# A change to a kernel

A Trainium2 kernel in raw Bass. Each change is traced through the code before it is run; then its result is given, and at the end why.

## The inputs

From the reference program:

~~~python
kernel_name = 'mk_conv_attn_hybrid_d2_conv_nchw128_r4_257eec'
~~~

The reference program's inputs, by name, type and shape:

~~~text
x: float32 [8, 32, 16, 16]
L0_conv_lin1_w: float32 [32, 32]
L0_conv_lin1_b: float32 [32]
L0_conv_dw_w: float32 [32, 1, 3, 3]
L0_conv_dw_b: float32 [32]
L0_conv_fc_in_w: float32 [32, 32]
L0_conv_mam_in_w: float32 [2, 32, 65]
L0_conv_mam_conv_w: float32 [2, 48, 4]
L0_conv_mam_conv_b: float32 [2, 48]
L0_conv_mam_dt_bias: float32 [2, 1]
L0_conv_mam_A_log: float32 [2, 1]
L0_conv_mam_D: float32 [2, 1]
L0_conv_mam_norm_w: float32 [2, 16]
L0_conv_mam_out_w: float32 [2, 16, 32]
L0_conv_fc_out_w: float32 [32, 32]
L0_conv_bn_g: float32 [32]
L0_conv_bn_b: float32 [32]
L0_conv_conv4_w: float32 [32, 32]
L0_conv_conv4_b: float32 [32]
L1_attn_W_Q: float32 [32, 32]
L1_attn_W_K: float32 [32, 32]
L1_attn_W_V: float32 [32, 32]
L1_ffn_router_w: float32 [32, 8]
L1_ffn_router_b: float32 [8]
L1_ffn_expert_w: float32 [8, 32, 32]
L1_ffn_expert_b: float32 [8, 32]
~~~

## The kernel

This version passes the check below. Parts that the changes do not touch are left out, as marked.

~~~python
from contextlib import ExitStack
import concourse.bass as bass
from concourse import mybir
F32 = mybir.dt.float32
BF16 = mybir.dt.bfloat16
ALU = mybir.AluOpType
ACT = mybir.ActivationFunctionType
AX_X = mybir.AxisListType.X
P = 128
B, C, H, W = 8, 32, 16, 16
L = H * W
BQ = P // C
BH = B // BQ
Q = 128
NC = L // Q
NBLK = BH * NC
N = BH * L
DIRS = 2
DI = 16
TAPS1 = 4
# ... lines 21 to 32 stand in the diff
           ("bn_avg", 128), ("bn_g", 1), ("bn_b", 1), ("conv4", 128), ("conv4_b", 1),
           ("centre", 128), ("mean32", 128), ("wq_t", 128), ("wk_t", 128), ("wv", 128),
           ("causal", 384)],
    "pd": [("router", 32), ("router_b", 128), ("experts", 256), ("experts_b", 128), ("rank", 128)],
}
def columns(pack):
    at, out = 0, {}
    for name, width in PACKS[pack]:
# ... lines 41 to 47 stand in the diff
            return ctx.enter_context(nc.sbuf_tensor(name, shape, dt))
        def sem(name):
            return ctx.enter_context(nc.semaphore(name))
        packs = {}
# ... lines 52 to 66 stand in the diff
        fold_w = sb("fold_w", [P, TAPS1, BQ, C])
        dt_w = sb("dt_w", [P, DIRS, BQ])
        pre = sb("pre", [P, 4, BH, L])
        tap3 = sb("tap3", [P, PAD, BH, L])
        s1 = sb("s1", [P, DIRS, BH, L])
        s2 = sb("s2", [P, DIRS, BH, L])
        cbd = sb("cbd", [P, DIRS, NBLK, BQ, Q])
        dt_raw = sb("dt_raw", [P, 32])
        dt_neg = sb("dt_neg", [P, 32])
        dt_exp = sb("dt_exp", [P, 32])
        dt_log = sb("dt_log", [P, 32])
        dt = sb("dt", [P, 32])
        dt_dir = sb("dt_dir", [P, DIRS, NBLK * BQ])
        neg_a = sb("neg_a", [P, 32])
        a_tok = sb("a_tok", [P, 32])
        da = sb("da", [P, 32])
        pfx = sb("pfx", [P, DIRS, BH, BQ, C])
        data1 = sb("data1", [P, DIRS, BQ * Q])
        lmat = sb("lmat", [P, 8, BQ * Q])
# ... lines 86 to 119 left out
        nmax = sb("nmax", [P, B, 2])
        prob = mmat[:, :, :, :].rearrange("p g q t -> p (g q t)")[:, 0:B * 384].rearrange("p (b t) -> p b t", b=B)
        probt = cbd[:, :, :, :, :].rearrange("p d k q t -> p (d k q t)")[:, 0:B * 384].rearrange("p (b t) -> p b t", b=B)
        den = sb("den", [P, B, NC])
        rden = sb("rden", [P, B, NC])
# ... lines 125 to 132 left out
        rank1 = sb("rank1", [P, BH, NC * BQ, E])
        best1 = sb("best1", [P, BH, NC * BQ])
        pick1 = sb("pick1", [P, BH, NC * BQ, E])
        rest = sb("rest", [P, BH, NC * BQ, E])
        top2 = sb("top2", [P, BH, NC * BQ])
        diff = sb("diff", [P, BH, NC * BQ])
        is2 = sb("is2", [P, BH, NC * BQ, E])
        rank2 = sb("rank2", [P, BH, NC * BQ, E])
        best2 = sb("best2", [P, BH, NC * BQ])
        pick2 = sb("pick2", [P, BH, NC * BQ, E])
        p2 = sb("p2", [P, BH, NC * BQ])
        psum2 = sb("psum2", [P, BH, NC * BQ])
        w1 = sb("w1", [P, BH, NC * BQ])
        w2 = sb("w2", [P, BH, NC * BQ])
        wsec = sb("wsec", [P, BH, NC * BQ, E])
        wfirst = sb("wfirst", [P, BH, NC * BQ, E])
        wtok = sb("wtok", [P, BH, NC * BQ, E])
        wtt = sb("wtt", [NC * BQ * E, BH, P])
        mix = lmat[:, :, :].rearrange("p g c -> p (g c)").rearrange("p (k e q c) -> p k e q c", k=NBLK, q=BQ, e=E)
# ... lines 152 to 159 stand in the diff
            "s1t_done dtbx_ready wbx_ready h_done h_copied y_done yd_ready yg_ready ysq_ready yms_done "
            "yln_ready yrs_ready yn_ready fold_done out_w_ready mq_ready o_done o_copied bn_stats_done "
            "bn_step bn_avg_done bn_var_ready bn_log bn_rs bn_scale_ready bn_shift_ready conv4_w_ready "
            "shift_done bias_ready conv4_done halved gate_ready x1_ready cen_done cen_ready csq_ready "
            "var_done l1_ready l1r_ready h1_ready q_done q_ready v_done v_copied bf_ready s_done nmax_ready "
            "prob_ready pt_done pt_copied o_att_done rden_ready normed_prob t2_ready cen2_done cen2_ready "
            "c2sq_ready var2_done l2_ready l2r_ready h2_ready router_done top1_ready is1_ready rank1_ready "
            "best1_ready pick1_ready rest_ready top2_ready diff_ready is2_ready rank2_ready best2_ready "
            "p2_ready psum2_ready w1_ready w2_ready wfirst_ready pick2_ready wsec_ready w_ready wt_done "
            "wt_copied e_done mix_ready summed last_summed mixed fin_ready".split())
        S = {n: sem(n) for n in names}
        block = ctx.enter_context(nc.Block())
        def blk_of(d, bh, step):
            return NC * bh + (step if d == 0 else NC - 1 - step)
        groups = [(d, bh, step) for d in range(DIRS) for bh in range(BH) for step in range(NC)]
        DT, CUM, HC, PB = 0, 32, 64, 192
        small = bank[7]
        dt_ps = small[:, DT:DT + 32]
        cum_ps = small[:, CUM:CUM + 32].rearrange("p (d g) -> p d g", d=DIRS)
        h_ps = small[:, HC:HC + DIRS * BH * C].rearrange("p (d b c) -> p d b c", d=DIRS, b=BH)
        pb_ps = small[:, PB:PB + BH * Q].rearrange("p (b q) -> p b q", b=BH)
        proj_bank = [bank[2], bank[3], bank[4], bank[5]]
        t_bank = bank[6]
        unit_bank = [bank[5], bank[4]]
# ... lines 184 to 194 stand in the diff
            return ap.rearrange("p (k q) -> p k q", q=Q)
        def half(ap, bh):
            return ap[:, L * bh:L * bh + L]
        def back(ap):
            n = ap.shape[-1]
            return ap[:, n - 1::-1] if len(ap.shape) == 2 else ap[:, :, n - 1::-1]
        def spread(ap, shape):
            names = "p a b"[:2 * len(ap.shape) - 1]
            parts = names.split()
# ... lines 204 to 224 stand in the diff
                    .then_inc(S["data1_ready"], 1)
            for q in range(BQ):
                pool.tensor_scalar(data1[:, 1, Q * q:Q * q + Q], packs["rev"], 1.0, None, ALU.mult)\
                    .then_inc(S["data1_ready"], 1)
            for s in range(1, TAPS1):
                pool.wait_ge(S["centred"], 3)
                pool.wait_ge(S["tap3_ready"], s)
                if s > 1:
                    pool.wait_ge(S["tapped3"], s - 1)
                pool.tensor_tensor(pre[:, 3, :, 0:L - s], tap3[:, s - 1, :, s:L], pre[:, 3, :, 0:L - s], ALU.add)\
                    .then_inc(S["tapped3"], 1)
            pool.wait_ge(S["pc_in"], 16)
            pool.tensor_scalar(idb[:, :], packs["ident"], 1.0, None, ALU.mult).then_inc(S["bf_ready"], 1)
            pool.tensor_scalar(caus[:, :], packs["causal"], 1.0, None, ALU.mult).then_inc(S["bf_ready"], 1)
            pool.wait_ge(S["x_in"], 16)
            pool.tensor_scalar(b_half[:, :], packs["conv4_b"], 0.5, None, ALU.mult).then_inc(S["halved"], 1)
            pool.tensor_scalar(x_half[:, :], x4[:, :], 0.5, None, ALU.mult).then_inc(S["halved"], 1)
            for k in range(NC):
                pool.wait_ge(S["mix_ready"], BQ)
                pool.tensor_tensor(mix[:, k, 0:E // 2, :, :], mix[:, k, 0:E // 2, :, :], mix[:, k, E // 2:E, :, :], ALU.add)\
                    .then_inc(S["summed"], 1)
# ... lines 246 to 265 stand in the diff
            act.activation(neg_a[:, :], packs["a_log"], ACT.Exp).then_inc(S["neg_a_ready"], 1)
            def centre_tap(n):
                act.wait_ge(S["proj_done"], PROJ_ORDER.index(n) + 1)
                act.activation(pre[:, n, :, :], proj_bank[n][:, :].rearrange("p (b l) -> p b l", b=BH), ACT.Copy,
                               scale=packs["tap_col"][:, TAPS1 * n + PAD:TAPS1 * n + TAPS1])\
                   .then_inc(S["centred"], 1)
            def other_taps(n):
                for s in range(1, TAPS1):
                    col = TAPS1 * n + PAD - s
                    act.activation(tap3[:, s - 1, :, :], proj_bank[n][:, :].rearrange("p (b l) -> p b l", b=BH),
                                   ACT.Copy, scale=packs["tap_col"][:, col:col + 1]).then_inc(S["tap3_ready"], 1)
            act.wait_ge(S["dt_step"], 2)
            act.activation(dt_exp[:, :], dt_neg[:, :], ACT.Exp).then_inc(S["dt_exp_done"], 1)
            act.wait_ge(S["dt_exp_done"], 1)
            act.activation(dt_log[:, :], dt_exp[:, :], ACT.Ln, bias=1.0).then_inc(S["dt_log_done"], 1)
            act.wait_ge(S["a_ready"], 1)
            act.activation(da[:, :], a_tok[:, :], ACT.Exp).then_inc(S["da_ready"], 1)
            centre_tap(0)
            centre_tap(2)
            act.wait_ge(S["cum_done"], 2)
            for d in range(DIRS):
                for bh in range(BH):
                    k = blk_of(d, bh, 1)
                    act.activation(pfx[:, d, bh, :, :], spread(cum_ps[:, d, BQ * k:BQ * k + BQ], [P, BQ, C]),
                                   ACT.Exp).then_inc(S["pfx_ready"], 1)
            act.preload_act_table(ACT.Silu)
            def silu(n):
                d, g = n // 2, n % 2
                if n == FOLDED:
                    act.wait_ge(S["proj_done"], PROJ_ORDER.index(n) + 1)
                    src = proj_bank[n][:, :].rearrange("p (b l) -> p b l", b=BH)
                else:
                    if n == 3:
                        act.wait_ge(S["tapped3"], PAD)
                    else:
                        act.wait_ge(S["tapped"], PAD * (n // 2 + 1))
                    src = pre[:, n, :, :]
                act.activation((s1, s2)[g][:, d, :, :], src, ACT.Silu, bias=packs["conv_b"][:, n:n + 1])\
# ... lines 304 to 310 stand in the diff
                                       ACT.Copy).then_inc(S["cbd_act"], 1)
            def state_copy(d, bh):
                act.wait_ge(S["h_done"], BH * d + bh + 1)
                act.activation(hst[:, d, bh, :], h_ps[:, d, bh, :], ACT.Copy).then_inc(S["h_copied"], 1)
            silu(0)
            silu(1)
            centre_tap(3)
            other_taps(3)
            silu(2)
            state_copy(0, 0)
            state_copy(0, 1)
            silu(3)
            act.preload_act_table_set("natural_log_exp_and_others")
            def square(u):
                d, bh = u // BH, u % BH
                act.wait_ge(S["yg_ready"], u + 1)
                act.activation(ysq[:, d, bh, :], yg[:, d, bh, :], ACT.Square).then_inc(S["ysq_ready"], 1)
            def rms(u):
                d, bh = u // BH, u % BH
                act.wait_ge(S["yms_done"], u + 1)
                act.activation(yln[:, d, bh, :], half(unit_bank[u % 2], 1), ACT.Ln, bias=eps[:, :]).then_inc(S["yln_ready"], 1)
                act.wait_ge(S["yln_ready"], u + 1)
                act.activation(yrs[:, d, bh, :], yln[:, d, bh, :], ACT.Exp, scale=-0.5).then_inc(S["yrs_ready"], 1)
            act.wait_ge(S["eps_ready"], 1)
# ... lines 335 to 344 left out
            for bh in range(BH):
                act.wait_ge(S["bn_stats_done"], bh + 1)
                act.activation(osb[:, bh, :], bank[bh][:, 0:L], ACT.Copy).then_inc(S["o_copied"], 1)
            act.wait_ge(S["bn_var_ready"], 1)
            act.activation(bn_v[:, 1:2], bn_v[:, 0:1], ACT.Ln, scale=-1.0, bias=eps[:, :]).then_inc(S["bn_log"], 1)
# ... lines 350 to 353 left out
            for bh in range(BH):
                act.wait_ge(S["conv4_done"], bh + 1)
                act.activation(gate[:, bh, :], bank[2 + bh][:, 0:L], ACT.Tanh, bias=bn_v[:, 5:6], scale=0.5)\
# ... lines 357 to 361 left out
            for bh in range(BH):
                act.wait_ge(S["var_done"], bh + 1)
                act.activation(l1[:, bh, :], bank[6 + bh][:, 0:L], ACT.Ln, bias=eps[:, :]).then_inc(S["l1_ready"], 1)
                act.wait_ge(S["l1_ready"], bh + 1)
                act.activation(l1r[:, bh, :], l1[:, bh, :], ACT.Exp, scale=-0.5).then_inc(S["l1r_ready"], 1)
            def probabilities(b):
                act.wait_ge(S["nmax_ready"], 2 * b + 2)
                sc = bank[3 + b % 3]
                act.activation(prob[:, b, 0:Q], sc[:, 0:Q], ACT.Exp, bias=nmax[:, b, 0:1],
                               accum_out=den[:, b, 0:1]).then_inc(S["prob_ready"], 1)
                act.activation(prob[:, b, Q:3 * Q], sc[:, Q:3 * Q], ACT.Exp, bias=nmax[:, b, 1:2],
                               accum_out=den[:, b, 1:2])\
                   .then_inc(S["prob_ready"], 1)
            def turned(b):
                act.wait_ge(S["pt_done"], b + 1)
                act.activation(probt[:, b, :], bank[6 + b % 2][:, 0:384], ACT.Copy).then_inc(S["pt_copied"], 1)
# ... lines 378 to 380 left out
            def ln2_root(bh):
                act.wait_ge(S["var2_done"], bh + 1)
                act.activation(l2[:, bh, :], bank[1 + bh][:, 0:L], ACT.Ln, bias=eps[:, :]).then_inc(S["l2_ready"], 1)
# ... lines 384 to 388 left out
            def w_copy(bh):
                act.wait_ge(S["wt_done"], bh + 1)
                act.activation(wtt[:, bh, :], wt_bank[bh][0:NC * BQ * E, 0:Q], ACT.Copy)\
                   .then_inc(S["wt_copied"], 1)
            def store_copy(k):
                act.wait_ge(S["mixed"], k + 1)
                act.activation(fin[:, k * Q:(k + 1) * Q], bank[k % 2 * 7][:, 0:Q], ACT.Copy)\
# ... lines 396 to 398 left out
            for b in range(2, B):
                probabilities(b)
                turned(b - 2)
            ln2_square(0)
            turned(6)
            turned(7)
            ln2_root(0)
            ln2_square(1)
            ln2_root(1)
            second_exp(0)
            w_copy(0)
            second_exp(1)
            store_copy(0)
            store_copy(1)
            w_copy(1)
            store_copy(2)
            store_copy(3)
        @block.tensor
        def _(pe):
            def keep_warm(n, scratch=7):
                for _ in range(n):
# ... lines 420 to 441 stand in the diff
                          packs["fc_out"][0:C, :], start=True, stop=True)
            pe.matmul(bank[6][:, 2 * P:3 * P], packs["wq_t"][0:C, :], packs["wk_t"][0:C, :],
                      start=True, stop=True).then_inc(S["fold_done"], 1)
            keep_warm(5, 7)
            pe.wait_ge(S["dt_w_ready"], 1)
            for bh in range(BH):
                pe.wait_ge(S["silu_done"], bh + 1)
                for c in range(NC):
                    k = NC * bh + c
                    mm = pe.matmul(dt_ps[:, 8 * k:8 * k + 8], o4[:, bh, PAD + Q * c:PAD + Q * c + Q],
                                   dt_w[:, :, :], start=True, stop=True)
            mm.then_inc(S["dt_done"], 1)
            def project(n):
                pe.wait_ge(S["proj_w_ready"], 1)
                pe.wait_ge(S["wc_copied"], 1)
                pe.matmul(proj_bank[n][:, :], proj_w[:, n, :, :], o4[:, :, PAD:PAD + L],
                          start=True, stop=True).then_inc(S["proj_done"], 1)
            def project_folded():
                pe.wait_ge(S["fold_w_ready"], 1)
                for k in range(TAPS1):
                    at = k if FOLDED < 2 else 2 * PAD - k
                    mm = pe.matmul(proj_bank[FOLDED][:, :], fold_w[:, k, :, :], o4[:, :, at:at + L],
                                   start=(k == 0), stop=(k == TAPS1 - 1))
                mm.then_inc(S["proj_done"], 1)
            def decay_sums():
                pe.wait_ge(S["a_ready"], 1)
                for d in range(DIRS):
                    pe.matmul(cum_ps[:, d, :], packs["tri"][:, P * d:P * d + P],
                              a_tok[:, :].rearrange("p (k d q) -> p d k q", d=DIRS, q=BQ)[:, d, :, :],
                              start=True, stop=True).then_inc(S["cum_done"], 1)
            def transposed(d):
                pe.wait_ge(S["s1_ready"], d + 1)
                if d == 0:
                    pe.wait_ge(S["out_w_ready"], DIRS)
                    pe.wait_ge(S["mq_ready"], 1)
                else:
                    pe.wait_ge(S["dtbx_ready"], 1)
                    pe.wait_ge(S["wbx_ready"], BH)
                for k in range(NBLK):
                    mm = pe.transpose(t_bank[:, Q * k:Q * k + Q], s1[:, d, k // NC, Q * (k % NC):Q * (k % NC) + Q],
                                      packs["ident"])
                mm.then_inc(S["s1t_done"], 1)
            def decays(i):
                d, bh, step = groups[i]
# ... lines 486 to 492 stand in the diff
                    col = 8 * k + 4 * d + q
                    mm = pe.transpose(dab_bank[i % 2][:, Q * q:Q * q + Q],
                                      da[:, col:col + 1].to_broadcast([P, P]),
                                      packs["ident"] if d == 0 else packs["rev"])
                mm.then_inc(S["dab_done"], 1)
            def products(i):
                d, bh, step = groups[i]
                k = blk_of(d, bh, step)
                pe.wait_ge(S["s1_ready"], d + 1)
                pe.wait_ge(S["cbd_dve"], len(CBD_DVE) * (d + 1))
                pe.wait_ge(S["cbd_act"], len(CBD_ACT) * (d + 1))
                if i < 2:
                    pe.wait_ge(S["tapped"], PAD)
                    pe.wait_ge(S["s2_ready"], 1)
                else:
                    pe.wait_ge(S["m_ready"], i - 1)
                c = cbd[:, d, k, :, :]
                pe.matmul(g_bank[i % 2][:, :], s1[:, d, bh, Q * (k % NC):Q * (k % NC) + Q],
                          c if d == 0 else back(c), start=True, stop=True).then_inc(S["g_done"], 1)
            def prefix_rows(d):
# ... lines 513 to 516 left out
                for bh in range(BH):
                    mm = pe.transpose(pb_ps[:, bh, :], pfx[:, d, bh, :, :].rearrange("p q c -> p (q c)"),
                                      packs["ident"])
                mm.then_inc(S["pfxb_done"], 1)
            def states(d, bh):
# ... lines 522 to 527 left out
                for q in range(BQ):
                    mm = pe.matmul(h_ps[C * q:C * q + C, d, bh, :], dtbx[:, d, k, q, :], wbx[:, d, bh, q, :],
                                   start=True, stop=True)
                mm.then_inc(S["h_done"], 1)
            def outputs(i):
                d, bh, step = groups[i]
                k = blk_of(d, bh, step)
                if i == 0:
                    pe.wait_ge(S["tap3_ready"], PAD)
                elif i == 2:
                    pe.wait_ge(S["tapped"], PAD * 2)
# ... lines 539 to 545 left out
                for q in range(BQ):
                    y = unit_bank[i // 2 % 2][C * q:C * q + C, Q * (k % NC):Q * (k % NC) + Q]
                    m = mmat[:, i, q, :]
                    mm = pe.matmul(y, dtbx[:, d, k, q, :], m if d == 0 else back(m), start=True, stop=(step == 0))
                    if step == 1:
                        r = slice(C * q, C * q + DI)
                        mm = pe.matmul(y, hst[r, d, bh, :], cpfx[r, d, bh, :], start=False, stop=True)
                mm.then_inc(S["y_done"], 1)
            def mean_squares(u):
                d, bh = u // BH, u % BH
                pe.wait_ge(S["ysq_ready"], u + 1)
                pe.matmul(half(unit_bank[u % 2], 1), packs["mean16"], ysq[:, d, bh, :], start=True, stop=True)\
# ... lines 558 to 598 left out
            def mixer_out(d, bh):
# ... lines 600 to 602 left out
                mm = pe.matmul(bank[bh][:, 0:L], out_w[:, d, :], yn[:, d, bh, :], start=(d == 0), stop=(d == 1))
                if d == 1:
                    mm.then_inc(S["o_done"], 1)
# ... lines 606 to 636 left out
            def values(bh):
                pe.wait_ge(S["h1_ready"], bh + 1)
                for c in range(NC):
                    mm = pe.matmul(bank[6 + bh][:, Q * c:Q * c + Q], h1[:, bh, Q * c:Q * c + Q], packs["wv"],
                                   start=True, stop=True)
                mm.then_inc(S["v_done"], 1)
# ... lines 643 to 658 left out
            def turn(b):
# ... lines 660 to 664 left out
                for k in range(3):
                    mm = pe.transpose(bank[6 + b % 2][:, Q * k:Q * k + Q], prob[:, b, Q * k:Q * k + Q], packs["ident"])
                mm.then_inc(S["pt_done"], 1)
# ... lines 668 to 686 left out
            def route_bias(bh):
                pe.wait_ge(S["pd_in"], 16)
                pe.wait_ge(S["ones_ready"], 1)
# ... lines 690 to 692 left out
            def route(bh):
                pe.wait_ge(S["h2_ready"], bh + 1)
                for c in range(NC):
                    mm = pe.matmul(bank[1 + bh][:, BQ * E * c:BQ * E * (c + 1)], h2[:, bh, Q * c:Q * c + Q],
                                   packs["router"], start=False, stop=(c == NC - 1))
                mm.then_inc(S["router_done"], 1)
            def experts(j):
# ... lines 700 to 702 left out
                if j == 0:
                    pe.wait_ge(S["pt_copied"], B)
                if j >= 4:
                    pe.wait_ge(S["mix_ready"], j - 3)
                for i in range(2):
                    mm = pe.matmul(e_bank[q][:, 256 * i:256 * i + 256], h2[r, bh, Q * i:Q * i + Q],
                                   packs["experts"][r, :], start=True, stop=True)
                mm.then_inc(S["e_done"], 1)
            def weights_turned(bh):
                pe.wait_ge(S["w_ready"], bh + 1)
                pe.transpose(wt_bank[bh][0:NC * BQ * E, 0:Q], wtok[:, bh, :, :], packs["ident"])\
                  .then_inc(S["wt_done"], 1)
            def mixed(k):
# ... lines 716 to 724 left out
                pe.matmul(o, packs["ident"], t2[:, bh, Q * (k % NC):Q * (k % NC) + Q], start=False, stop=False)
# ... lines 726 to 733 left out
                for e in range(terms):
                    mm = pe.matmul(o, mix[:, k, e, :, :], packs["ident"], start=False, stop=(e == terms - 1))
                mm.then_inc(S["mixed"], 1)
# ... lines 737 to 741 left out
            for b in range(1, B):
# ... lines 743 to 762 left out
            experts(0)
            experts(1)
            route_bias(1)
            experts(2)
            route(1)
            experts(3)
            keep_warm(4, 0)
            weights_turned(0)
            experts(4)
            experts(5)
            experts(6)
            experts(7)
            mixed(0)
            mixed(1)
            weights_turned(1)
            mixed(2)
            mixed(3)
        @block.vector
        def _(dve):
# ... lines 782 to 811 stand in the diff
                              mask_q.to_broadcast([P, DIRS, BQ]), ALU.mult).then_inc(S["dt_w_ready"], 1)
            dve.tensor_tensor(proj_w[:, :, :, :],
                              wc[:, 0:128].rearrange("p (n o c) -> p n o c", n=4, o=1).to_broadcast([P, 4, BQ, C]),
                              packs["mask4"].rearrange("p (n q c) -> p n q c", n=1, c=1).to_broadcast([P, 4, BQ, C]),
                              ALU.mult).then_inc(S["proj_w_ready"], 1)
            dve.wait_ge(S["fold_done"], 1)
            dve.wait_ge(S["pc_in"], 16)
            for d in range(DIRS):
                dve.scalar_tensor_tensor(out_w[:, d, :], bank[6][:, P * d:P * d + P], packs["norm_w"][:, d:d + 1],
                                         packs["mask"], ALU.mult, ALU.mult).then_inc(S["out_w_ready"], 1)
# ... lines 822 to 827 stand in the diff
            dve.wait_ge(S["proj_w_ready"], 1)
            dve.tensor_tensor(fold_w[:, :, :, :],
                              proj_w[:, FOLDED:FOLDED + 1, :, :].to_broadcast([P, TAPS1, BQ, C]),
                              packs["taps"].rearrange("p (k o c) -> p k o c", o=1, c=C).to_broadcast([P, TAPS1, BQ, C]),
                              ALU.mult).then_inc(S["fold_w_ready"], 1)
            dve.wait_ge(S["dt_log_done"], 1)
            dve.scalar_tensor_tensor(dt[:, :], dt_raw[:, :], 0.0, dt_log[:, :], ALU.max, ALU.add)\
               .then_inc(S["dt_ready"], 1)
            dve.wait_ge(S["dt_ready"], 1)
            dve.wait_ge(S["neg_a_ready"], 1)
            dve.scalar_tensor_tensor(a_tok[:, :], dt[:, :], -1.0, neg_a[:, :], ALU.mult, ALU.mult)\
               .then_inc(S["a_ready"], 1)
            dve.tensor_copy(dt_dir[:, :, :].rearrange("p d (k q) -> p k d q", q=BQ),
                            dt[:, :].rearrange("p (k d q) -> p k d q", d=DIRS, q=BQ)).then_inc(S["dt_dir_ready"], 1)
            dve.wait_ge(S["da_ready"], 1)
            dve.tensor_tensor(da[:, :], da[:, :], packs["keep_da"], ALU.mult).then_inc(S["da_masked"], 1)
            def tap(n, s):
                if s == 1:
                    dve.wait_ge(S["centred"], n // 2 + 1)
                else:
                    dve.wait_ge(S["tapped"], PAD * (n // 2) + s - 1)
                src = proj_bank[n][:, :].rearrange("p (b l) -> p b l", b=BH)
                to, of = (slice(s, L), slice(0, L - s)) if n < 2 else (slice(0, L - s), slice(s, L))
                col = TAPS1 * n + PAD - s
                dve.scalar_tensor_tensor(pre[:, n, :, to], src[:, :, of], packs["tap_col"][:, col:col + 1],
# ... lines 853 to 859 stand in the diff
                       .then_inc(S["cbd_dve"], 1)
            def scan(i):
                d = groups[i][0]
                dve.wait_ge(S["dab_done"], i + 1)
                if i == 0 or i == 4:
                    dve.wait_ge(S["data1_ready"], BQ * (d + 1))
                dve.tensor_tensor_scan(lmat[:, i, :], dab_bank[i % 2][:, :], data1[:, d, :], 0.0,
                                       ALU.mult, ALU.add).then_inc(S["scanned"], 1)
            def times(i):
                dve.wait_ge(S["g_done"], i + 1)
                dve.wait_ge(S["scanned"], i + 1)
                dve.tensor_tensor(mmat[:, i, :, :], g_bank[i % 2][:, :].rearrange("p (q t) -> p q t", q=BQ),
                                  lmat[:, i, :].rearrange("p (q t) -> p q t", q=BQ), ALU.mult)\
                   .then_inc(S["m_ready"], 1)
            def weigh(d):
                dve.wait_ge(S["s1t_done"], d + 1)
                dve.wait_ge(S["dt_dir_ready"], 1)
                dve.tensor_tensor(dtbx[:, d, :, :, :].rearrange("p k q c -> p (k q) c"),
                                  t_bank[:, :].rearrange("p (k c) -> p k c", c=C),
# ... lines 879 to 893 left out
            def gated(u):
                d, bh = u // BH, u % BH
                dve.wait_ge(S["y_done"], 2 * (u + 1))
                dve.scalar_tensor_tensor(yd[:, d, bh, :], s1[:, d, bh, :], packs["skip_d"][:, d:d + 1],
                                         half(unit_bank[u % 2], 0), ALU.mult, ALU.add).then_inc(S["yd_ready"], 1)
# ... lines 899 to 952 left out
            dve.scalar_tensor_tensor(bn_mv[:, 1:2], bn_mv[:, 0:1], bn_mv[:, 0:1], bn_mv[:, 1:2], ALU.mult, ALU.add)\
# ... lines 954 to 967 left out
            dve.scalar_tensor_tensor(bn_v[:, 5:6], bank[7][:, 2:3], -0.5, b_half[:, :], ALU.mult, ALU.add)\
               .then_inc(S["bias_ready"], 1)
            dve.wait_ge(S["halved"], 2)
            for bh in range(BH):
                dve.wait_ge(S["gate_ready"], bh + 1)
                dve.scalar_tensor_tensor(x1[:, bh, :], gate[:, bh, :], 3.0, half(x_half[:, :], bh), ALU.add, ALU.mult)\
# ... lines 974 to 1000 left out
            def residual(bh):
                dve.wait_ge(S["o_att_done"], BQ * (bh + 1))
                dve.tensor_tensor(t2[:, bh, :], bank[1 + bh][:, 0:L], x1[:, bh, :], ALU.add).then_inc(S["t2_ready"], 1)
# ... lines 1004 to 1030 left out
            def find_rest(bh):
                dve.wait_ge(S["pick1_ready"], bh + 1)
                dve.scalar_tensor_tensor(rest[:, bh, :, :], pick1[:, bh, :, :], MASKED, logits[bh],
                                         ALU.mult, ALU.add).then_inc(S["rest_ready"], 1)
# ... lines 1035 to 1048 left out
            def find_psum2(bh):
                dve.wait_ge(S["p2_ready"], bh + 1)
                dve.tensor_scalar(psum2[:, bh, :], p2[:, bh, :], 1.0, None, ALU.add).then_inc(S["psum2_ready"], 1)
# ... lines 1052 to 1067 left out
            def find_weights(bh):
                dve.wait_ge(S["wsec_ready"], bh + 1)
                dve.wait_ge(S["wfirst_ready"], bh + 1)
                dve.tensor_tensor(wtok[:, bh, :, :], wsec[:, bh, :, :], wfirst[:, bh, :, :], ALU.add).then_inc(S["w_ready"], 1)
            def weighted(q, blks):
# ... lines 1073 to 1077 left out
                dve.tensor_tensor(mix[:, blks[0]:blks[0] + n, :, q, :],
                                  e_bank[q][:, :].rearrange("p (k e c) -> p k e c", k=NC, e=E)[:, c0:c0 + n, :, :],
                                  w4[:, c0:c0 + n, q, :].rearrange("p k (e o) -> p k e o", o=1).to_broadcast([P, n, E, C]),
# ... lines 1081 to 1084 left out
            for b in range(1, B - 1):
# ... lines 1086 to 1136 left out
            dve.tensor_tensor(mix[:, 3, 0:E // 2, :, :], mix[:, 3, 0:E // 2, :, :], mix[:, 3, E // 2:E, :, :], ALU.add)\
               .then_inc(S["last_summed"], 1)
def pack_inputs(inp):
    import numpy as np
    f = np.float32
    g = {k: np.asarray(v) for k, v in inp.items()}
    get = lambda n: g["L0_conv_" + n]
    rows = np.arange(P)
    img, ch = rows // C, rows % C
    def rep(a):
        return np.tile(a.reshape(C, -1), (BQ, 1))
    def bd(a):
        n = a.shape[1]
        o = np.zeros((P, BQ * n), f)
        for q in range(BQ):
            o[C * q:C * q + C, n * q:n * q + n] = a
        return o
    def top(a):
        o = np.zeros((P, a.shape[1]), f)
        o[:C] = a
        return o
    def upper(cols):
        o = np.zeros((P, DIRS), f)
        for d in range(DIRS):
            for q in range(BQ):
# ... lines 1162 to 1176 stand in the diff
    for d in range(DIRS):
        taps[d, 0] = np.concatenate([cw[d, 16:32], cw[d, 0:16]]).T
        taps[d, 1, :, :DI] = cw[d, 32:48].T
        taps[d, 1, TAPS1 - 1, DI:] = 1.0
        conv_b[:, :, 2 * d] = np.concatenate([cb[d, 16:32], cb[d, 0:16]])
        conv_b[:, :DI, 2 * d + 1] = cb[d, 32:48]
    v["taps"] = np.tile(taps[FOLDED // 2, FOLDED % 2].reshape(1, -1), (P, 1))
    v["tap_col"] = np.tile(taps.transpose(3, 0, 1, 2).reshape(C, 16), (BQ, 1))
    v["conv_b"] = conv_b.reshape(P, 4)
    v["mask4"] = (img[:, None] == np.arange(BQ)[None]).astype(f)
    per_unit = lambda a: np.tile(np.broadcast_to(a.reshape(1, DIRS, 1), (NBLK, DIRS, BQ)).reshape(1, -1), (P, 1))
    v["dt_bias"], v["a_log"] = per_unit(get("mam_dt_bias")), per_unit(get("mam_A_log"))
    keep = np.ones((P, NBLK, DIRS, BQ), f)
    keep[0, :, 0] = 0.0
    keep[P - 1, :, 1] = 0.0
    v["keep_da"] = keep.reshape(P, 32)
    v["skip_d"] = upper([np.full(DI, get("mam_D")[d, 0], f) for d in range(DIRS)])
    r, t = rows[:, None], rows[None]
    v["tri"] = np.concatenate([(r <= t), (r >= t)], 1).astype(f)
    wo = get("mam_out_w")
    v["out_t"] = np.zeros((P, 2 * P), f)
    for d in range(DIRS):
        for q in range(BQ):
            v["out_t"][:C, P * d + C * q + DI:P * d + C * q + C] = wo[d].T
    v["fc_out"] = top(np.tile(get("fc_out_w"), (1, BQ)))
    v["norm_w"] = upper(list(get("mam_norm_w")))
    same = img[:, None] == img[None]
    v["mask"] = same.astype(f)
    v["mean16"] = (same & (ch[:, None] >= DI)).astype(f) / f(DI)
    v["bn_avg"] = (ch[:, None] == ch[None]).astype(f) / f(BQ)
    v["bn_g"], v["bn_b"], v["conv4_b"] = rep(get("bn_g")), rep(get("bn_b")), rep(get("conv4_b"))
    v["conv4"] = bd(get("conv4_w"))
    v["mean32"] = same.astype(f) / f(C)
    v["centre"] = np.eye(P, dtype=f) - v["mean32"]
    v["wq_t"] = top(np.tile(g["L1_attn_W_Q"].T, (1, BQ)))
    v["wk_t"] = top(np.tile(g["L1_attn_W_K"].T, (1, BQ)))
    v["wv"] = bd(g["L1_attn_W_V"])
    tri = np.where(t > r, f(MASKED), f(0.0)).astype(f)
    v["causal"] = np.concatenate([tri, np.zeros((P, P), f), tri], 1)
    v["router"] = bd(g["L1_ffn_router_w"])
    v["router_b"] = np.tile(g["L1_ffn_router_b"].reshape(1, E), (P, 16))
    v["experts"] = np.tile(g["L1_ffn_expert_w"].transpose(1, 0, 2).reshape(C, E * C), (BQ, 1))
    eb = np.zeros((BQ, E, BQ, C), f)
    for q in range(BQ):
        eb[q, :, q] = g["L1_ffn_expert_b"]
    v["experts_b"] = np.tile(eb.reshape(BQ * E, P), (BQ, 1))
# ... lines 1223 to 1231 stand in the diff
    import numpy as np
    import concourse.bacc as _bacc
    from concourse import mybir as _mybir
    from concourse.bass_utils import run_bass_kernel_spmd as _run
    arrays = pack_inputs(inputs)
    nc = _bacc.Bacc("TRN2", target_bir_lowering=False, num_devices=1)
    args = [nc.dram_tensor(f"in_{n}", a.shape, _mybir.dt.float32, kind="ExternalInput").ap()
            for n, a in arrays.items()]
    out = nc.dram_tensor("out_0", (P, N), _mybir.dt.float32, kind="ExternalOutput").ap()
    program(nc, *args, out)
    r = _run(nc, [{f"in_{n}": a for n, a in arrays.items()}], core_ids=[0])
    o = r.results[0]["out_0"]
    return np.ascontiguousarray(o.reshape(BQ, C, BH, H, W).transpose(2, 0, 1, 3, 4).reshape(B, C, H, W))
~~~

## The check

Each version is built for the chip and then run in the instruction-level simulator with its race detector on. The run must end, and the outputs must be finite and agree with the reference within bounds. A version can fail by a data race, a semaphore race, a deadlock, NaN or inf, wrong values, a read of memory that it has not written, or a refusal by the build. The simulator fills memory that was never written with NaN and refuses most reads of bytes that still belong to an earlier tile.

## Change 1, to the kernel above

~~~diff
--- before.py
+++ after.py
@@ -21,12 +21,16 @@
 FOLDED = 1
 PAD = TAPS1 - 1
 HP, WP = H + 2, W + 2
+SHIFTS = 3
+IMROWS = SHIFTS * C + SHIFTS
+PACK_ROWS = {"pw": C}
 E = 8
 EPS = 1e-5
 MASKED = -1.0e30
 PACKS = {
-    "pa": [("lin1", 128), ("ident", 128), ("lin1_b", 1), ("dw", 9), ("dw_b", 1)],
-    "pb": [("fc_in_t", 128), ("mam_in", 130), ("taps", TAPS1 * C), ("tap_col", 16), ("mask4", 4), ("conv_b", 4),
+    "pa": [("lin1", 32), ("dw", 96), ("dw_b", 1), ("mask4", 4)],
+    "pw": [("fc_in_t", 128), ("mam_in", 130)],
+    "pb": [("ident", 128), ("taps", TAPS1 * C), ("tap_col", 16), ("conv_b", 4),
            ("dt_bias", 32), ("a_log", 32), ("keep_da", 32), ("skip_d", 2), ("rev", 128),
            ("tri", 256)],
     "pc": [("out_t", 256), ("fc_out", 128), ("norm_w", 2), ("mask", 128), ("mean16", 128),
@@ -41,7 +45,7 @@
         out[name] = (at, at + width)
         at += width
     return out, at
-def program(nc, x_in, pa_in, pb_in, pc_in, pd_in, out):
+def program(nc, x_in, im_in, pa_in, pw_in, pb_in, pc_in, pd_in, out):
     ctx = ExitStack()
     with ctx:
         def sb(name, shape, dt=F32):
@@ -52,15 +56,13 @@
         tiles = {}
         for pack in PACKS:
             where, width = columns(pack)
-            tiles[pack] = sb(pack, [P, width])
+            tiles[pack] = sb(pack, [PACK_ROWS.get(pack, P), width])
             for name, (a, b) in where.items():
                 packs[name] = tiles[pack][:, a:b]
         x4 = sb("x4", [P, N])
         warm = sb("warm", [P, 512], BF16)
-        o1p = sb("o1p", [P, BH, HP, WP])
-        diag = sb("diag", [P, 9, P])
-        conv = sb("conv", [P, 2, BH, L])
-        convs = sb("convs", [P, BH, L])
+        im = sb("im", [IMROWS, B, HP * W])
+        conv_w = sb("conv_w", [IMROWS, SHIFTS, C])
         o4 = sb("o4", [P, BH, L + 2 * PAD])
         wc = sb("wc", [P, 130])
         proj_w = sb("proj_w", [P, 4, BQ, C])
@@ -152,8 +154,8 @@
         fin = sb("fin", [P, N])
         bank = [ctx.enter_context(nc.psum_tensor(f"bank{i}", [P, 512], F32)) for i in range(8)]
         names = (
-            "x_in pa_in pb_in pc_in pd_in stored warmed zeroed ones_ready eps_ready lin1_done lin1_copied "
-            "diag_ready conv_part taps_done conv_summed silu_done wc_done wc_copied dt_w_ready proj_w_ready "
+            "x_in im_in pa_in pw_in pb_in pc_in pd_in stored warmed zeroed ones_ready eps_ready "
+            "conv_w_ready conv_done silu_done wc_done wc_copied dt_w_ready proj_w_ready "
             "fold_w_ready dt_done proj_done tap3_ready tapped3 centred tapped s1_ready s2_ready cbd_dve "
             "cbd_act dt_step dt_exp_done dt_log_done dt_ready dt_dir_ready neg_a_ready a_ready da_ready "
             "da_masked cum_done pfx_ready pfxb_done cpfx_ready data1_ready dab_done scanned g_done m_ready "
@@ -184,11 +186,8 @@
         dab_bank = [bank[0], bank[1]]
         g_bank = [bank[2], bank[3]]
         e_bank = [bank[3], bank[4], bank[5], bank[6]]
-        lin1_bank = [bank[0], bank[3]]
         conv_bank = [bank[1], bank[4]]
         wt_bank = [bank[7], bank[1]]
-        PE_TAPS = [0, 1, 2, 3]
-        DVE_TAPS = [4, 5, 6, 7, 8]
         PROJ_ORDER = [0, 2, 1, 3]
         CBD_DVE, CBD_ACT = [0, 1], [2, 3]
         def blocks(ap):
@@ -204,21 +203,21 @@
             return ap.rearrange(f"{' '.join(parts[:-1])} ({parts[-1]} o) -> {' '.join(parts)} o", o=1).to_broadcast(shape)
         @block.sync
         def _(sp):
-            sp.dma_start(x4[:, :], x_in).then_inc(S["x_in"], 16)
+            for bh in range(BH):
+                sp.dma_start(im[:, BQ * bh:BQ * bh + BQ, :], im_in[:, BQ * bh:BQ * bh + BQ, :]).then_inc(S["im_in"], 16)
             sp.dma_start(tiles["pb"][:, :], pb_in).then_inc(S["pb_in"], 16)
             sp.dma_start(tiles["pc"][:, :], pc_in).then_inc(S["pc_in"], 16)
             sp.dma_start(tiles["pd"][:, :], pd_in).then_inc(S["pd_in"], 16)
+            sp.dma_start(x4[:, :], x_in).then_inc(S["x_in"], 16)
             for k in range(NBLK):
                 sp.wait_ge(S["fin_ready"], k + 1)
                 sp.dma_start(out[:, k * Q:(k + 1) * Q], fin[:, k * Q:(k + 1) * Q]).then_inc(S["stored"], 16)
             sp.wait_ge(S["stored"], 16 * NBLK)
         @block.gpsimd
         def _(pool):
-            pool.memset(o1p[:, :, :, :], 0.0).then_inc(S["zeroed"], 1)
             pool.memset(o4[:, :, :], 0.0).then_inc(S["zeroed"], 1)
             pool.memset(cbd[:, :, :, :, :], 0.0).then_inc(S["zeroed"], 1)
             pool.memset(ones[:, :], 1.0).then_inc(S["ones_ready"], 1)
-            pool.wait_ge(S["pa_in"], 16)
             pool.wait_ge(S["pb_in"], 16)
             for q in range(BQ):
                 pool.tensor_scalar(data1[:, 0, Q * q:Q * q + Q], packs["ident"], 1.0, None, ALU.mult)\
@@ -246,20 +245,15 @@
         @block.scalar
         def _(act):
             act.dma_start(tiles["pa"][:, :], pa_in).then_inc(S["pa_in"], 16)
+            act.dma_start(tiles["pw"][:, :], pw_in).then_inc(S["pw_in"], 16)
             act.preload_act_table(ACT.Silu)
+            act.wait_ge(S["wc_done"], 1)
+            act.activation(wc[:, :], bank[2][:, 0:130], ACT.Copy).then_inc(S["wc_copied"], 1)
             act.wait_ge(S["zeroed"], 1)
             act.wait_ge(S["pa_in"], 16)
             for bh in range(BH):
-                act.wait_ge(S["lin1_done"], bh + 1)
-                act.activation(o1p[:, bh, 1:H + 1, 1:W + 1],
-                               lin1_bank[bh][:, 0:L].rearrange("p (h w) -> p h w", h=H),
-                               ACT.Identity, bias=packs["lin1_b"]).then_inc(S["lin1_copied"], 1)
-            act.wait_ge(S["wc_done"], 1)
-            act.activation(wc[:, :], bank[2][:, 0:130], ACT.Copy).then_inc(S["wc_copied"], 1)
-            act.wait_ge(S["zeroed"], 2)
-            for bh in range(BH):
-                act.wait_ge(S["conv_summed"], bh + 1)
-                act.activation(o4[:, bh, PAD:PAD + L], convs[:, bh, :], ACT.Silu, bias=packs["dw_b"])\
+                act.wait_ge(S["conv_done"], bh + 1)
+                act.activation(o4[:, bh, PAD:PAD + L], conv_bank[bh][:, 0:L], ACT.Silu, bias=packs["dw_b"])\
                    .then_inc(S["silu_done"], 1)
             act.preload_act_table_set("natural_log_exp_and_others")
             act.wait_ge(S["pb_in"], 16)
@@ -304,7 +298,7 @@
                    .then_inc(S["s2_ready" if g else "s1_ready"], 1)
                 if g:
                     act.wait_ge(S["s2_ready"], d + 1)
-                    act.wait_ge(S["zeroed"], 3)
+                    act.wait_ge(S["zeroed"], 2)
                     for q in CBD_ACT:
                         r = slice(C * q, C * q + DI)
                         act.activation(cbd[r, d, :, q, :], blocks(s2[r, d, :, :].rearrange("p b l -> p (b l)")),
@@ -420,22 +414,16 @@
                     pe.matmul(bank[scratch][:, :], warm[:, 0:P], warm[:, :], start=True, stop=True)
             pe.wait_ge(S["warmed"], 1)
             keep_warm(8, 7)
-            pe.wait_ge(S["pa_in"], 16)
-            pe.wait_ge(S["x_in"], 16)
-            for bh in range(BH):
-                pe.matmul(lin1_bank[bh][:, 0:L], packs["lin1"], half(x4[:, :], bh), start=True, stop=True)\
-                  .then_inc(S["lin1_done"], 1)
-            pe.wait_ge(S["pb_in"], 16)
-            pe.matmul(bank[2][:, 0:130], packs["fc_in_t"][0:C, :], packs["mam_in"][0:C, :],
-                      start=True, stop=True).then_inc(S["wc_done"], 1)
-            pe.wait_ge(S["diag_ready"], len(PE_TAPS))
-            for bh in range(BH):
-                pe.wait_ge(S["lin1_copied"], bh + 1)
-                for i, t in enumerate(PE_TAPS):
-                    mm = pe.matmul(conv_bank[bh][:, 0:L], diag[:, t, :],
-                                   o1p[:, bh, t // 3:t // 3 + H, t % 3:t % 3 + W],
-                                   start=(i == 0), stop=(i == len(PE_TAPS) - 1))
-                mm.then_inc(S["conv_part"], 1)
+            pe.wait_ge(S["pw_in"], 16)
+            pe.matmul(bank[2][:, 0:130], packs["fc_in_t"], packs["mam_in"], start=True, stop=True).then_inc(S["wc_done"], 1)
+            pe.wait_ge(S["conv_w_ready"], 1)
+            for bh in range(BH):
+                pe.wait_ge(S["im_in"], 16 * (bh + 1))
+                for r in range(SHIFTS):
+                    for q in range(BQ):
+                        mm = pe.matmul(conv_bank[bh][C * q:C * q + C, 0:L], conv_w[:, r, :],
+                                       im[:, BQ * bh + q, W * r:W * r + L], start=(r == 0), stop=(r == SHIFTS - 1))
+                mm.then_inc(S["conv_done"], 1)
             pe.wait_ge(S["pc_in"], 16)
             for d in range(DIRS):
                 pe.matmul(bank[6][:, P * d:P * d + P], packs["out_t"][0:C, P * d:P * d + P],
@@ -486,7 +474,7 @@
                 k = blk_of(d, bh, step)
                 if i < 2:
                     pe.wait_ge(S["da_masked"], 1)
-                    pe.wait_ge(S["conv_summed"], 2)
+                    pe.wait_ge(S["silu_done"], 2)
                 else:
                     pe.wait_ge(S["scanned"], i - 1)
                 for q in range(BQ):
@@ -782,30 +770,9 @@
             dve.memset(warm[:, :], 0.0).then_inc(S["warmed"], 1)
             dve.memset(eps[:, :], EPS).then_inc(S["eps_ready"], 1)
             dve.wait_ge(S["pa_in"], 16)
-            for t in PE_TAPS:
-                dve.tensor_scalar(diag[:, t, :], packs["ident"], packs["dw"][:, t:t + 1], None, ALU.mult)\
-                   .then_inc(S["diag_ready"], 1)
-            steps = 0
-            for i, t in enumerate(DVE_TAPS):
-                for bh in range(BH):
-                    win = o1p[:, bh, t // 3:t // 3 + H, t % 3:t % 3 + W]
-                    to = conv[:, i % 2, bh, :].rearrange("p (h w) -> p h w", h=H)
-                    if i == 0:
-                        dve.wait_ge(S["lin1_copied"], bh + 1)
-                        dve.tensor_scalar(to, win, packs["dw"][:, t:t + 1], None, ALU.mult)\
-                           .then_inc(S["taps_done"], 1)
-                    else:
-                        dve.wait_ge(S["taps_done"], steps - 1)
-                        dve.scalar_tensor_tensor(to, win, packs["dw"][:, t:t + 1],
-                                                 conv[:, (i + 1) % 2, bh, :].rearrange("p (h w) -> p h w", h=H),
-                                                 ALU.mult, ALU.add).then_inc(S["taps_done"], 1)
-                    steps += 1
-            for bh in range(BH):
-                dve.wait_ge(S["conv_part"], bh + 1)
-                dve.wait_ge(S["taps_done"], steps - 1 + bh)
-                dve.tensor_tensor(convs[:, bh, :], conv_bank[bh][:, 0:L],
-                                  conv[:, (len(DVE_TAPS) + 1) % 2, bh, :], ALU.add).then_inc(S["conv_summed"], 1)
-            dve.wait_ge(S["pb_in"], 16)
+            dve.tensor_tensor(conv_w[:, :, :], packs["dw"][0:IMROWS, :].rearrange("p (r c) -> p r c", r=SHIFTS),
+                              packs["lin1"][0:IMROWS, :].rearrange("p (o c) -> p o c", o=1)
+                              .to_broadcast([IMROWS, SHIFTS, C]), ALU.mult).then_inc(S["conv_w_ready"], 1)
             dve.wait_ge(S["wc_copied"], 1)
             mask_q = packs["mask4"].rearrange("p (o q) -> p o q", o=1)
             dve.tensor_tensor(dt_w[:, :, :], spread(wc[:, 128:130], [P, DIRS, BQ]),
@@ -822,6 +789,7 @@
             dve.scalar_tensor_tensor(mq[:, :], bank[6][:, 2 * P:3 * P], float(C) ** -0.5, packs["mask"],
                                      ALU.mult, ALU.mult).then_inc(S["mq_ready"], 1)
             dve.wait_ge(S["dt_done"], 1)
+            dve.wait_ge(S["pb_in"], 16)
             dve.tensor_tensor(dt_raw[:, :], dt_ps, packs["dt_bias"], ALU.add).then_inc(S["dt_step"], 1)
             dve.wait_ge(S["dt_step"], 1)
             dve.scalar_tensor_tensor(dt_neg[:, :], dt_raw[:, :], -1.0, dt_raw[:, :], ALU.mult, ALU.min).then_inc(S["dt_step"], 1)
@@ -853,7 +821,7 @@
                                          pre[:, n, :, to], ALU.mult, ALU.add).then_inc(S["tapped"], 1)
             def own_rows(d):
                 dve.wait_ge(S["s2_ready"], d + 1)
-                dve.wait_ge(S["zeroed"], 3)
+                dve.wait_ge(S["zeroed"], 2)
                 for q in CBD_DVE:
                     r = slice(C * q, C * q + DI)
                     dve.tensor_copy(cbd[r, d, :, q, :], blocks(s2[r, d, :, :].rearrange("p b l -> p (b l)")))\
@@ -1162,15 +1130,22 @@
                 o[C * q + DI:C * q + C, d] = cols[d]
         return o
     v = {}
-    v["lin1"] = bd(get("lin1_w"))
+    lin1 = np.zeros((P, C), f)
+    lin1[:SHIFTS * C] = np.tile(get("lin1_w"), (SHIFTS, 1))
+    lin1[SHIFTS * C:IMROWS] = get("lin1_b")[None]
+    v["lin1"] = lin1
+    dw = get("dw_w").reshape(C, 3, SHIFTS).transpose(2, 1, 0).reshape(SHIFTS, 3 * C)
+    v["dw"] = np.zeros((P, 3 * C), f)
+    v["dw"][:SHIFTS * C] = np.repeat(dw, C, axis=0)
+    v["dw"][SHIFTS * C:IMROWS] = dw
     v["ident"] = np.eye(P, dtype=f)
     v["rev"] = np.eye(P, dtype=f)[::-1]
-    v["lin1_b"], v["dw_b"], v["dw"] = rep(get("lin1_b")), rep(get("dw_b")), rep(get("dw_w").reshape(C, 9))
-    v["fc_in_t"] = top(np.tile(get("fc_in_w").T, (1, BQ)))
+    v["dw_b"] = rep(get("dw_b"))
+    v["fc_in_t"] = np.tile(get("fc_in_w").T, (1, BQ))
     win = get("mam_in_w")
     z, xs, bm, cm, dt = (win[:, :, a:b] for a, b in ((0, 16), (16, 32), (32, 48), (48, 64), (64, 65)))
-    v["mam_in"] = top(np.concatenate(
-        [np.concatenate([bm[d], xs[d], cm[d], z[d]], 1) for d in range(DIRS)] + [dt[0], dt[1]], 1))
+    v["mam_in"] = np.concatenate(
+        [np.concatenate([bm[d], xs[d], cm[d], z[d]], 1) for d in range(DIRS)] + [dt[0], dt[1]], 1)
     cw, cb = get("mam_conv_w"), get("mam_conv_b")
     taps = np.zeros((DIRS, 2, TAPS1, C), f)
     conv_b = np.zeros((BQ, C, 4), f)
@@ -1223,9 +1198,14 @@
     v["rank"] = np.tile((E - np.arange(E, dtype=f)).reshape(1, E), (P, 16))
     arrays = {"x4": np.ascontiguousarray(
         g["x"].reshape(BH, BQ, C, L).transpose(1, 2, 0, 3).reshape(P, N))}
+    xp = np.zeros((C + 1, B, HP, WP), f)
+    xp[:C, :, 1:H + 1, 1:W + 1] = g["x"].transpose(1, 0, 2, 3)
+    xp[C, :, 1:H + 1, 1:W + 1] = 1.0
+    moved = [xp[:, :, :, s:s + W].reshape(C + 1, B, HP * W) for s in range(SHIFTS)]
+    arrays["im"] = np.ascontiguousarray(np.concatenate([m[:C] for m in moved] + [m[C:] for m in moved], 0))
     for pack, parts in PACKS.items():
         for name, width in parts:
-            assert v[name].shape == (P, width), (name, v[name].shape)
+            assert v[name].shape == (PACK_ROWS.get(pack, P), width), (name, v[name].shape)
         arrays[pack] = np.ascontiguousarray(np.concatenate([v[name] for name, _ in parts], 1).astype(f, copy=False))
     return arrays
 def kernel(**inputs):
~~~

### Trace

1. Hunks in order.
   - Constants: `SHIFTS = 3`, `IMROWS = 99`, `PACK_ROWS`. Pack `pa` becomes lin1/dw/dw_b/mask4, `pw` is new with 32 rows, and `ident` moves to `pb`.
   - Signature: `im_in` and `pw_in` are added.
   - Buffers: `o1p`, `diag`, `conv`, `convs` go; `im [99, 8, 288]` and `conv_w [99, 3, 32]` arrive.
   - Semaphores: `im_in`, `pw_in`, `conv_w_ready`, `conv_done` arrive; the lin1/diag/taps/conv_part/conv_summed ones go.
   - `lin1_bank` and the tap lists go.
   - sync: two `im` DMAs on one semaphore come first; `x4` goes last.
   - gpsimd: one memset and the `pa_in` wait go.
   - scalar: `pw` DMA added, `wc` copy moved up, Silu reads `conv_bank` directly, `zeroed` 3 becomes 2.
   - tensor: lin1 and tap matmuls are replaced by 24 matmuls into banks 1 and 4. `decays` waits `silu_done` 2.
   - vector: the tap chain is replaced by one `conv_w` product; the `pb_in` wait moves down; `zeroed` becomes 2.
   - Host: new `lin1`, `dw`, `im`, and 32-row `fc_in_t` and `mam_in`.

2. Do host arrays and arguments line up? Insertion order is x4, im, then pa, pw, pb, pc, pd, matching `program(nc, x_in, im_in, pa_in, pw_in, pb_in, pc_in, pd_in, out)`. `fc_in_t` is (32, 128) and `mam_in` (32, 130), both matching `PACK_ROWS`. `dw` is (128, 96), `lin1` (128, 32). The shapes close.

3. Is the arithmetic that of the old two-stage convolution? `dw` is transposed to [kw, kh, c], so weight row 32s+i, column 32r+c holds dw[c, r, s]. Multiplied by `lin1` row i, it gives lin1_w[i, c]·dw[c, r, s]. The `im` row 32s+i is channel i of the padded image moved s columns, and `W * r:W * r + L` moves it r rows; the last slice is 32:288 of 288. Rows 96, 97, 98 hold shifted ones with zero border, times dw·lin1_b, so the bias vanishes in the padding as it did in the zeroed border of `o1p`. Image `BQ * bh + q` lands on partitions `C * q`, the layout of x4. Values agree.

4. Are the convolution matmuls legal, and do start flags destroy each other? The stationary operand is 99×32, the moving one 99×256, and the output is 32 partitions at 0, 32, 64, 96 of one bank. For bh=0 the order is r=0 with q=0..3 (all start), r=1 with q=0..3, r=2 with q=0..3 (all stop). Four groups are open in bank 1 together. The Trainium skill, PSUM page, states that the clear reaches only the quadrants written and that groups in different quadrants are independent. Each q owns a quadrant, so no partial sum is lost; bank 4 likewise.

5. Is the DVE product legal? `conv_w` is [99, 3, 32], `dw` is viewed likewise, and `lin1` is broadcast over r. All start at partition 0 in SBUF, and `dve.wait_ge(S["pa_in"], 16)` stands before it. PE waits on `conv_w_ready` 1. Closed.

6. Who orders moved reads of `pb`? gpsimd keeps `pb_in`. On DVE, `mask4` is now in `pa`; `norm_w` and `mask` follow `pc_in`; `dt_bias` follows the moved `pb_in`, and `taps`, `keep_da` and `tap_col` come later still. PE lost its own `pb_in` wait: `tri` follows `a_ready`, raised by DVE after `pb_in`; `ident` in `decays` follows `da_masked`; in `transposed` it follows `s1_ready`, raised by ScalarE after its `pb_in` wait. `pw` is covered by `pe.wait_ge(S["pw_in"], 16)`. These are ordered.

7. Who reads banks 1 and 4 before they are rewritten? Silu reads both and raises `silu_done` 1 and 2. PE waits for each before that half's dt matmuls, so for both ahead of `project(2)` into bank 4, and `decays` waits `silu_done` 2 for bank 1. Bank 2 is read into `wc` before `wc_copied`, which `project` awaits. No collision is seen.

8. Do the `zeroed` counts still name the right memset? o4 gives 1, cbd gives 2. ScalarE waits 1 before writing o4; the cbd writers wait 2. This agrees. `pool.wait_ge(S["x_in"], 16)` still guards `x_half`; other readers of x4 may stand in left-out lines and cannot be judged.

9. Can the startup lock up? PE needs `warmed`, `pw_in`, `conv_w_ready`, `im_in`; ScalarE needs `wc_done`, then `conv_done`; DVE needs `pa_in`, then `wc_copied`, then `fold_done`. PE reaches `fold_done` without DVE beyond `conv_w_ready`, and `dt_w_ready` follows `wc_copied`. There is no cycle. In space, 9,216 + 384 bytes replace 13,344, and the packs change little.

10. The new DMA pair: `sp.dma_start(im[:, BQ * bh:BQ * bh + BQ, :], ...).then_inc(S["im_in"], 16)` for bh=0 and 1, issued with no wait between. PE does `pe.wait_ge(S["im_in"], 16 * (bh + 1))`: 16 for bh=0, 32 for bh=1. Does 16 mean the first DMA has landed?

11. Each DMA's 16 is made of separate pieces. The slowest dim is 99 rows, so by the DMA page's rule k is 11: five units post at once and eleven as engines finish. Suppose both DMAs are issued: 5 + 5 units are present immediately, and six more engine completions, from either DMA, make 16. The first DMA may then have data outstanding on five or more engines while PE reads `im[:, 0, 0:256]`. The skill names this pattern: with two DMAs in flight on one semaphore, a wait for 16·(k+1) can pass before DMA k landed, and completion is not FIFO per issuing engine.

12. Could another line close it? `pw_in` and `conv_w_ready` concern other transfers, and nothing before the first convolution matmul waits for 32. The wait for 32 at bh=1 is complete, but it follows the bh=0 reads. `stored` also collects several DMAs, but its one wait is for the total 64, so it does not share the ambiguity. The other input semaphores count one DMA each.

13. Weighing: shapes, values, banks, moved pack reads and startup order hold. The fault is the wait for 16 on `im_in`, which increments of either `im` DMA can meet. Its consequence, a read of `im` not yet written, depends on the schedule; the ambiguous wait itself stands in the program. The expected first report is a semaphore race on `im_in`. The remaining doubt is whether the detector treats two DMAs of one queue as ordered.

Verdict before the run: it fails with a semaphore race (chance of passing: 23 in 100).

### Result

The version failed with a semaphore race.

~~~text
SemaphoreRace: PE (I-299) waits for semaphore $101 im_in >= 16, which can be met by SP (I-52) (incremented it to 16) and also by SP (I-53) (incremented it to 32): on hardware the wait may pass after either.
~~~

## Trying a fix

Steps 10 and 11 found it. SP's I-52 and I-53 are the two `im` DMAs, both counted on `im_in` (semaphore $101); PE's I-299 is the bh=0 wait for 16. Each half needs its own semaphore, which keeps the loads concurrent.

~~~diff
--- before.py
+++ after.py
@@ -155,5 +155,5 @@
         bank = [ctx.enter_context(nc.psum_tensor(f"bank{i}", [P, 512], F32)) for i in range(8)]
         names = (
-            "x_in im_in pa_in pw_in pb_in pc_in pd_in stored warmed zeroed ones_ready eps_ready "
+            "x_in im0_in im1_in pa_in pw_in pb_in pc_in pd_in stored warmed zeroed ones_ready eps_ready "
             "conv_w_ready conv_done silu_done wc_done wc_copied dt_w_ready proj_w_ready "
             "fold_w_ready dt_done proj_done tap3_ready tapped3 centred tapped s1_ready s2_ready cbd_dve "
@@ -205,5 +205,6 @@
         def _(sp):
             for bh in range(BH):
-                sp.dma_start(im[:, BQ * bh:BQ * bh + BQ, :], im_in[:, BQ * bh:BQ * bh + BQ, :]).then_inc(S["im_in"], 16)
+                sp.dma_start(im[:, BQ * bh:BQ * bh + BQ, :], im_in[:, BQ * bh:BQ * bh + BQ, :])\
+                  .then_inc(S[f"im{bh}_in"], 16)
             sp.dma_start(tiles["pb"][:, :], pb_in).then_inc(S["pb_in"], 16)
             sp.dma_start(tiles["pc"][:, :], pc_in).then_inc(S["pc_in"], 16)
@@ -419,5 +420,5 @@
             pe.wait_ge(S["conv_w_ready"], 1)
             for bh in range(BH):
-                pe.wait_ge(S["im_in"], 16 * (bh + 1))
+                pe.wait_ge(S[f"im{bh}_in"], 16)
                 for r in range(SHIFTS):
                     for q in range(BQ):
~~~

Each new semaphore receives exactly one DMA's 16, so a wait for 16 names that transfer alone and precedes every read of its half of `im`. One semaphore more is still fewer than the kernel had before the change. The main risk is a fault hidden so far: a reader of `x4` or of a moved pack in left-out lines that relied on a removed wait. The printed readers appear ordered. Chance of passing: 85 in 100.

The patched version passed the check.

The pass confirms that counting each `im` load on its own semaphore removes the reported race, and no hidden fault showed in the simulator; the patched version was not run on a chip. The patch cures the fault: each wait for 16 now has a single source. It costs one semaphore and gives up no overlap, since both loads are still issued back to back. The printed code shows no other place to mend.

## Why change 1 failed

The rule is on the Trainium skill's DMA page: a semaphore counts engine completions, completion is not FIFO per issuing engine, and with two DMAs in flight on one semaphore a wait for the first DMA's share can pass before it has landed. Before the change, x4 came in one DMA on `x_in`, so the wait had one source.

On a chip. By that page, the first convolution matmuls may read parts of `im` that have not landed. That is not run.

The trace in hindsight. Steps 10 and 11 decided it, and both hold. With 99 rows, the largest divisor up to 16 is 11, so 5 + 5 early units plus six completions make 16. Even if all six are the first load's, five of its eleven are outstanding, so "five or more" holds. Step 9's 9,216 + 384 and 13,344 bytes recount correctly.

Step 8 left other readers of `x4` to left-out lines. The result settles step 13's doubt: the check does not treat these two DMAs of one queue as ordered. The patched version's pass supports steps 2 to 9 in the simulator only.

To carry over. When one load is split into several DMAs issued without waits on a shared semaphore, check every wait below the total of their increments, since increments of a later DMA can meet it; one semaphore per load in flight removes the ambiguity.
